# A change to a kernel

A Trainium2 kernel in raw Bass. Each change is traced through the code before it is run; then its result is given, and at the end why.

## The inputs

From the reference program:

~~~python
kernel_name = 'mk_early_fusion_d4_tok_img256_r4_555438'
~~~

The reference program's inputs, by name, type and shape:

~~~text
x: float32 [4, 1, 128, 512]
txt: float32 [4, 512, 64]
L0_tok_W: float32 [64, 64]
L0_tok_b: float32 [64]
L0_tok_pos_embed: float32 [1, 1024, 64]
L0_attn_Wq: float32 [64, 64]
L0_attn_bq: float32 [64]
L0_attn_Wk: float32 [64, 64]
L0_attn_bk: float32 [64]
L0_attn_Wv: float32 [64, 64]
L0_attn_bv: float32 [64]
L0_ffn_Wr: float32 [64, 8]
L0_ffn_br: float32 [8]
L0_ffn_W1: float32 [8, 64, 128]
L0_ffn_b1: float32 [8, 128]
L0_ffn_W2: float32 [8, 128, 64]
L0_ffn_b2: float32 [8, 64]
L0_ffn_gamma: float32 [64]
L0_ffn_beta: float32 [64]
L1_attn_w_qkv: float32 [192, 64]
L1_attn_b_qkv: float32 [192]
L1_attn_w_proj: float32 [64, 64]
L1_attn_b_proj: float32 [64]
L1_ffn_route_id: int32 [64]
L1_ffn_Wi: float32 [128, 64]
L1_ffn_bi: float32 [128]
L1_ffn_Wr: float32 [2, 16, 128, 128]
L1_ffn_br: float32 [2, 16, 128]
L1_ffn_Ws: float32 [2, 1, 128, 128]
L1_ffn_bs: float32 [2, 1, 128]
L1_ffn_Wo: float32 [64, 128]
L1_ffn_bo: float32 [64]
L2_attn_W: float32 [64, 64]
L2_attn_b: float32 [64]
L2_ffn_router_w: float32 [32, 64]
L2_ffn_router_b: float32 [32]
L2_ffn_W1: float32 [32, 64, 16]
L2_ffn_b1: float32 [32, 16]
L2_ffn_W2: float32 [32, 16, 64]
L2_ffn_b2: float32 [32, 64]
L3_attn_ln_gamma: float32 [64]
L3_attn_ln_beta: float32 [64]
L3_attn_Wq: float32 [64, 64]
L3_attn_bq: float32 [64]
L3_attn_Wk: float32 [64, 64]
L3_attn_bk: float32 [64]
L3_attn_Wv: float32 [64, 64]
L3_attn_bv: float32 [64]
L3_attn_Wpos: float32 [64, 64]
L3_attn_u_bias: float32 [4, 16]
L3_attn_v_bias: float32 [4, 16]
L3_attn_Wout: float32 [64, 64]
L3_attn_bout: float32 [64]
L3_ffn_ln1_w: float32 [64]
L3_ffn_ln2_w: float32 [64]
L3_ffn_wq: float32 [64, 64]
L3_ffn_wk: float32 [32, 64]
L3_ffn_wv: float32 [32, 64]
L3_ffn_wo: float32 [64, 64]
L3_ffn_router_w: float32 [8, 64]
L3_ffn_w1: float32 [8, 170, 64]
L3_ffn_w2: float32 [8, 64, 170]
L3_ffn_w3: float32 [8, 170, 64]
~~~

## The kernel

This version passes the check below. Parts that the changes do not touch are left out, as marked.

~~~python
import concourse.bass as bass
from concourse import mybir
from contextlib import ExitStack
import numpy as np
# ... lines 5 to 10 stand in the diff
B, D, P = 4, 64, 128
NP_, NT = 1024, 512
S = NP_ + NT
T = S // P
TP = NP_ // P
NB = S // 512
# ... lines 17 to 22 left out
HEADS, DH = 4, 16
E3, HC3 = 8, 85
TOPK = 64
# ... lines 26 to 28 left out
NEG = -4e30
# ... lines 30 to 32 left out
SIGNALS = {
# ... lines 34 to 58 left out
    "attn3a": {"queries_alone": 24, "probs_ready": 24, "pt_by_act": 48, "scores_ready": 24, "side_ready": 24,
        "pt_psum": 72, "ctx_ready": 24, "vec_step": 48, "side_read": 24, "max_ready": 24, "pt_by_vec": 24,
        "ctx_copied": 24},
    "rel3b": {"pool_step": 6, "rot_used": 6, "qv_ready": 6, "content_ready": 6, "q_psum": 6, "k_psum": 6,
        "rot_psum": 6, "k_copied": 6, "rot_ready": 6},
# ... lines 64 to 80 stand in the diff
        ("wr0", 65, E0), ("w1_0", 65, E0 * F0), ("w2_0", P, E0 * D), ("b2_0", P, E0 * D), ("gamma0", P, D), ("beta0", P, D),
        ("q1", 65, D), ("k1", 65, D), ("v1", 65, D), ("proj1", 65, D),
        ("wi1", 65, HID1), ("ws1", P, 2 * HID1), ("bs1", P, 2), ("wo1", P, D), ("bo1", P, D),
        ("w2a", 65, D), ("rw2", 65, E2), ("w1_2", P, C2 * P), ("w2_2", P, C2 * D), ("b2_2", P, D),
# ... lines 85 to 93 stand in the diff
for _name, _rows, _cols in const_layout():
    CONST_AT[_name] = (_rows, _at, _cols)
# ... lines 96 to 101 stand in the diff
        names = ["phase_left", "res_free"] + sorted({n for p in SIGNALS.values() for n in p})
# ... lines 103 to 109 left out
        return sum(SIGNALS[p].get(name, 0) for p in phases[:phases.index(phase)])
    def ended(self, phase):
        return (self.phases(phase).index(phase) + 1) * ENGINES
    def end_pass(self, eng, passes):
        eng.drain().then_inc(self.pass_ended, 1)
# ... lines 115 to 124 left out
class Phase:
    def __init__(self, ledger, name):
        self.led, self.name, self.mine = ledger, name, {}
    def mark(self, name):
        self.mine[name] = self.mine.get(name, 0) + 1
        seen = self.led.seen.setdefault(self.name, {})
        seen[name] = seen.get(name, 0) + 1
        return self.led.sems[name], 1
    def after(self, name, k):
        return self.led.sems[name], self.led.before(self.name, name) + k
    def own(self, name):
        return self.after(name, self.mine[name])
    def leave(self, eng):
        eng.drain().then_inc(self.led.sems["phase_left"], 1)
        eng.wait_ge(self.led.sems["phase_left"], self.led.ended(self.name))
PLAN = [
    ["embed", "attn0", "mean0"],
    ["route0"],
    ["moe0", "qkv1", "attn1", "moe1", "sim2", "attn2", "moe2", "rel3a", "attn3a", "rel3b", "attn3b",
# ... lines 144 to 159 stand in the diff
        sq = sb("sq", [P, T, D])
        ctxt = sb("ctxt", [P, T, D])
        res = sb("res", [P, T, D])
        v = sb("v", [P, T, D])
        hall = sb("hall", [P, B, T * D])
        xt = sb("xt", [P, S])
# ... lines 166 to 176 stand in the diff
        rowsum = sb("rowsum", [P, 48])
        qz = sb("qz", [P, HEADS, 2, P])
        rinv = sb("rinv", [P, 48])
# ... lines 180 to 195 left out
        ps = ctx.enter_context(nc.psum_tensor("ps", [P, 8, 512], F32))
        xp = qup[0:65, 0, 0:NP_]
        txt_in = qup[:, 1, 0:(T - TP) * D].rearrange("p (t d) -> p t d", d=D)
        prob = big[:, 0:2 * S].rearrange("p (s n) -> p s n", s=2)
# ... lines 200 to 207 left out
        qt = qlo[:, 0, :]
        kt = qlo[:, 1, :]
# ... lines 210 to 217 stand in the diff
        xx = big[:, 4608:4608 + T * P].rearrange("p (t r d) -> p t r d", r=2, d=D)
        def K(name):
            rows, at, cols = CONST_AT[name]
            return cst[0:rows, at:at + cols]
# ... lines 222 to 228 stand in the diff
        cand_left = spare[:, n_cand:2 * n_cand]
# ... lines 230 to 234 left out
        led = Ledger(nc, ctx)
        def dsem(name):
            return ctx.enter_context(nc.semaphore(name))
        consts_in = dsem("consts_in")
        patches_in = dsem("patches_in")
# ... lines 240 to 246 stand in the diff
                eng.wait_ge(*ph.own("vec_step"))
            return link
        def pool_chain(ph, pool):
            def link(ins):
                ins.then_inc(*ph.mark("pool_step"))
                pool.wait_ge(*ph.own("pool_step"))
# ... lines 253 to 257 left out
        def norm_vec(ph, dve, src, dst, n, centre=True, eps=LN_EPS):
# ... lines 259 to 288 left out
                nc.gpsimd.tensor_tensor(st[:, 4, t], st[:, 3, t], K("half")[:, t], ALU.pow).then_inc(*ph.mark("rstd_ready"))
# ... lines 290 to 293 left out
        def ready_vec(ph, dve, name="normed"):
            nc.vector.tensor_copy(st[:, 15, 0:1], st[:, 4, 0:1]).then_inc(*ph.mark(name))
        def transpose_pe(ph, src, banks, width=D):
# ... lines 297 to 300 left out
        def transpose_act(ph, act, dst, banks, n0=0, width=D):
# ... lines 302 to 304 left out
        def rows_pe(ph, w, src, banks, name, n=D):
# ... lines 306 to 357 left out
        def stack_act(ph, act):
            transpose_act(ph, act, xt, [0, 1, 2])
            for i, (hd, j, w) in enumerate(stack_blocks()):
                act.wait_ge(*ph.after("stack_psum", i + 1))
                nc.scalar.activation((q_stack, k_stack)[w][:, hd, 512 * j:512 * (j + 1)].bitcast(F32R), ps[:, 3 + i % 5, :],
                                     ACT.Identity, scale=(float(32 ** -0.5), 1.0)[w]).then_inc(*ph.mark("high_ready"))
        def stack_vec(ph, dve):
            for i, (hd, j, w) in enumerate(stack_blocks()):
                dve.wait_ge(*ph.after("high_ready", i + 1))
                for a, b in (((64, 128),), ((32, 64), (96, 128)))[w]:
                    part = (q_stack, k_stack)[w][a:b, hd, 512 * j:512 * (j + 1)]
                    ins = nc.vector.scalar_tensor_tensor(part.bitcast(F32R), ps[a:b, 3 + i % 5, :],
                                                         (float(32 ** -0.5), 1.0)[w], part, ALU.mult, ALU.subtract)
                ins.then_inc(*ph.mark("low_ready"))
            for i in range(2):
# ... lines 373 to 379 stand in the diff
            return sum(groups(kind, q) for _, q in units_of(kind)[:u])
        def slot_of(kind, u):
            return 0 if kind == "attn2" else u % 2
# ... lines 383 to 399 stand in the diff
            link = pool_chain(ph, pool)
            for u, (hd, q) in enumerate(units_of(kind)):
                slot, rows = head_rows(kind, hd)
                if u >= 2:
                    pool.wait_ge(*ph.after("side_ready" if kind.startswith("attn3") else "scores_ready", u - 1))
                src = qlo[rows, hd % 2, :] if kind.startswith("attn3") else qt[rows, :]
                nc.gpsimd.tensor_copy(qz[rows, slot, u % 2, :], src[:, q * P:(q + 1) * P]).then_inc(*ph.mark("queries_alone"))
                pool.wait_ge(*ph.own("queries_alone"))
        def attn_pe(ph, pe, kind):
            units = units_of(kind)
            def scores(u, j):
# ... lines 411 to 415 left out
                bank = ps[:, 3 * (u % 2) + j, :]
# ... lines 417 to 513 left out
            eng.wait_ge(*ph.after("pt_psum", before_groups(kind, u) + g + 1))
# ... lines 515 to 517 left out
        def attn_act(ph, act, kind):
            units = units_of(kind)
            def exps(u):
                q = units[u][1]
                n = tiles(kind, q) * P
                if kind == "attn2":
                    act.wait_ge(*ph.after("sparse_ready", u + 1))
                    src, bias = sparse, 0.0
                else:
                    act.wait_ge(*ph.after("max_ready", u + 1))
                    src = ps[:, 3 * (u % 2):3 * (u % 2) + NB, :].rearrange("p b n -> p (b n)")[:, 0:n]
                    bias = negmax[:, u:u + 1]
                if kind == "attn2" and u >= 1:
# ... lines 531 to 538 stand in the diff
                if u >= 2:
                    act.wait_ge(*ph.after("sparse_ready", u - 1))
                nc.scalar.copy(row_copy[u % 2], ps[:, 3 * (u % 2):3 * (u % 2) + NB, :].rearrange("p b n -> p (b n)"))\
                    .then_inc(*ph.mark("row_copied"))
            if kind == "attn2":
                copy_row(0)
                copy_row(1)
            else:
                exps(0)
            for u in range(len(units)):
                if kind == "attn2":
                    if u + 2 < len(units):
                        copy_row(u + 2)
                    exps(u)
                for g in range(groups(kind, units[u][1])):
                    if copier(kind, g) == "pt_by_act":
                        copy_group(ph, act, kind, u, g, nc.scalar.copy)
                    if g == 0 and u + 1 < len(units) and kind != "attn2" and not kind.startswith("attn3"):
                        exps(u + 1)
                if u + 1 < len(units) and kind.startswith("attn3"):
                    exps(u + 1)
        def attn_vec(ph, dve, kind, dest):
# ... lines 561 to 576 left out
            def place_side(u):
                hd, q = units[u]
                flat = ps[:, 3 * (u % 2):3 * (u % 2) + NB, :].rearrange("p b n -> p (b n)")
                dve.wait_ge(*ph.after("scores_ready", u + 1))
# ... lines 581 to 586 left out
                dve.wait_ge(*ph.own("side_read"))
            def maxima(u):
                hd, q = units[u]
                n = tiles(kind, q) * P
# ... lines 591 to 599 stand in the diff
                    def beside(step):
                        if ahead and step == 4:
# ... lines 602 to 605 left out
                    src = cand[u % 2]
                    for r in range(TOPK // 8):
                        nc.vector.max(top8[:, r, :], src).then_inc(*ph.mark("vec_step"))
                        k = ph.mine["vec_step"]
                        beside(2 * r)
                        dve.wait_ge(*ph.after("vec_step", k))
                        nc.vector.match_replace(cand_left, top8[:, r, :], src, -4.0).then_inc(*ph.mark("vec_step"))
# ... lines 613 to 615 left out
                        src = cand_left
# ... lines 617 to 627 left out
                    with dve.If(any_row > 0):
                        src = row
                        for r in range(TOPK // 8):
                            nc.vector.max(top8[:, r, :], src)
                            dve.drain()
                            nc.vector.match_replace(sparse, top8[:, r, :], src, -4.0)
                            dve.drain()
                            src = sparse
                        nc.vector.scalar_tensor_tensor(sparse, sparse, -3.0, row, ALU.is_lt, ALU.mult)
# ... lines 637 to 649 stand in the diff
                    candidates(0, i)
                dve.wait_ge(*ph.own("cand_step"))
# ... lines 652 to 656 left out
            for u in range(len(units)):
# ... lines 658 to 670 left out
                dve.wait_ge(*ph.after("probs_ready", u + 1))
# ... lines 672 to 677 stand in the diff
            def put(u, hd, q, o, r):
                return nc.vector.tensor_scalar(ctxt[:, q, w * hd:w * hd + w], o, r, None, ALU.mult)
            return put
# ... lines 681 to 693 left out
        def _(sp):
# ... lines 695 to 701 stand in the diff
            sp.dma_start(kup[0:D, 0, :], pe_up).then_inc(consts_in, 16)
            sp.dma_start(kup[0:D, 1, :], pe_up).then_inc(consts_in, 16)
            def load_tokens(b):
                sp.dma_start(xp, patches[bass.ds(b, 1), :, :].rearrange("a p n -> (a p) n")).then_inc(patches_in, 16)
                sp.dma_start(txt_in, txt[bass.ds(b, 1), :, :].rearrange("a (t p) d -> (a p) t d", p=P)).then_inc(patches_in, 16)
# ... lines 707 to 740 left out
        def _(pool):
# ... lines 742 to 754 left out
            with pool.Fori(0, B) as b:
# ... lines 756 to 771 left out
                nc.gpsimd.tensor_tensor(st[:, 4, :], st[:, 3, :], K("half")[:, T:2 * T], ALU.pow).then_inc(*ph.mark("rstd_ready"))
# ... lines 773 to 777 left out
                for half, name in enumerate(("rel3a", "rel3b")):
# ... lines 779 to 786 left out
                    for i in range(2 * NB):
# ... lines 788 to 794 left out
                        pool.wait_ge(*ph.own("rot_used"))
                    ph.leave(pool)
                    ph = Phase(led, "attn3" + "ab"[half])
                    attn_pool(ph, pool, "attn3" + "ab"[half])
                    ph.leave(pool)
# ... lines 800 to 817 stand in the diff
                led.end_pass(pool, b + (B + 2))
        @block.scalar
        def _(act):
# ... lines 821 to 837 left out
            with act.Fori(0, B) as b:
# ... lines 839 to 886 left out
                for half, name in enumerate(("rel3a", "rel3b")):
# ... lines 888 to 891 left out
                    for i in range(2 * NB):
                        s, j = i // NB, i % NB
                        hd = 2 * half + s
                        bank, cols = 4 * (i % 2), slice(512 * j, 512 * (j + 1))
# ... lines 896 to 898 left out
                        nc.scalar.activation(qv[0:DH, i % 2, :], ps[0:DH, bank, :], ACT.Identity,
                                             bias=bias3[0:DH, hd:hd + 1], scale=0.125).then_inc(*ph.mark("qv_ready"))
                        if half == 0 and i == 0:
                            act.wait_ge(*ph.after("upper_cleared", 1))
                        for content in (qlo, qup):
                            ins = nc.scalar.activation(content[64:80, s, cols], ps[64:80, bank, :], ACT.Identity,
                                                       bias=bias3[64:80, hd:hd + 1], scale=0.125)
# ... lines 906 to 908 left out
                    attn_act(ph, act, "attn3" + "ab"[half])
                    ph.leave(act)
# ... lines 911 to 921 stand in the diff
                transpose_act(ph, act, xt, [0, 1, 2], n0=NB)
                for j in range(NB):
                    nc.scalar.copy(x_high[:, 512 * j:512 * (j + 1)].bitcast(F32R), ps[:, j, :]).then_inc(*ph.mark("high_ready"))
                act.wait_ge(*ph.after("exp_in", 1))
                nc.scalar.activation(lg[:, 1, :], lg[:, 0, :], ACT.Exp).then_inc(*ph.mark("exp_out"))
# ... lines 927 to 931 left out
                ph.leave(act)
# ... lines 933 to 941 stand in the diff
                ins.then_inc(*ph.mark("emb_psum"))
# ... lines 943 to 948 left out
                pe.wait_ge(*ph.after("normed", 1))
# ... lines 950 to 958 left out
            with pe.Fori(0, B) as b:
# ... lines 960 to 1091 left out
                pe.wait_ge(*ph.after("xt_copied", NB))
                rows_pe(ph, W("wout3"), xt, [3, 4], "proj_psum")
                pe.wait_ge(*ph.after("normed", 1))
# ... lines 1095 to 1114 stand in the diff
                pe.wait_ge(*ph.after("xt_copied", NB))
                rows_pe(ph, W("wo4"), xt, [3, 4], "proj_psum")
                pe.wait_ge(*ph.after("normed", 1))
                transpose_pe(ph, xx.rearrange("p t r d -> p t (r d)"), [0, 1, 2], width=P)
                pe.wait_ge(*ph.after("xt_copied", 2 * NB))
# ... lines 1120 to 1134 left out
                for n in range(NB * E3):
                    j, e = n // E3, n % E3
                    for c in range(2):
# ... lines 1138 to 1142 left out
                        for k, name in enumerate(("gate_psum", "up_psum")):
                            at = (k * E3 * 2 + 2 * e + c) * HC3
# ... lines 1145 to 1155 left out
        def _(dve):
# ... lines 1157 to 1163 stand in the diff
            nc.vector.tensor_copy(experts[0:D, :].bitcast(F32R), experts_in[0:D, :])
            for rows in (xt[D:P, :], mean_t[D:P, :], w1s[D:P, :, :], klo[D:P, :, :], kup[D:P, :, :], qz[:, :, :, :]):
                nc.vector.memset(rows, 0.0)
            nc.vector.drain()
# ... lines 1168 to 1229 left out
            with dve.Fori(0, B) as b:
# ... lines 1231 to 1287 left out
                nc.vector.tensor_reduce(st[:, 3, :], sq[:, :, :], AX.X, ALU.add).then_inc(*ph.mark("var_ready"))
# ... lines 1289 to 1353 left out
                for i in range(2):
                    dve.wait_ge(*ph.after("proj_psum", i + 1))
                    link(nc.vector.tensor_tensor(h[:, 6 * i:6 * i + 6, :], rows_bank([3, 4], i), h[:, 6 * i:6 * i + 6, :], ALU.add))
                norm_vec(ph, dve, h[:, :, :], y[:, :, :], 1)
# ... lines 1358 to 1375 stand in the diff
                for i in range(2):
                    dve.wait_ge(*ph.after("proj_psum", i + 1))
                    ins = nc.vector.tensor_tensor(y[:, 6 * i:6 * i + 6, :], rows_bank([3, 4], i), y[:, 6 * i:6 * i + 6, :], ALU.add)
                ins.then_inc(*ph.mark("proj_read"))
                dve.wait_ge(*ph.own("proj_read"))
                norm_vec(ph, dve, y[:, :, :], x[:, :, :], 1, centre=False, eps=RMS_EPS)
                for half in range(2):
                    link(nc.vector.tensor_tensor(xx[:, :, half, :], x[:, :, :], per_token(K("rms2")), ALU.mult))
                ready_vec(ph, dve)
                link(nc.vector.tensor_tensor(y[:, :, :], y[:, :, :], h[:, :, :], ALU.add))
                for j in range(NB):
                    cols = slice(512 * j, 512 * (j + 1))
# ... lines 1388 to 1438 left out
                        mix(n // E3 - 1)
# ... lines 1440 to 1445 stand in the diff
    i = np.arange(P)
    c["ident"] = np.eye(P)
# ... lines 1448 to 1468 left out
    for hd in range(HEADS):
# ... lines 1470 to 1507 left out
    for hd in range(HEADS):
# ... lines 1509 to 1522 left out
    turned = np.concatenate([np.arange(DH // 2, DH), np.arange(DH // 2)])
# ... lines 1524 to 1535 left out
    for name, (rows, at, cols) in CONST_AT.items():
        assert c[name].shape == (rows, cols), (name, c[name].shape)
        part = c[name]
# ... lines 1539 to 1557 left out
~~~

## The check

Each version is built for the chip and then run in the instruction-level simulator with its race detector on. The run must end, and the outputs must be finite and agree with the reference within bounds. A version can fail by a data race, a semaphore race, a deadlock, NaN or inf, wrong values, a read of memory that it has not written, or a refusal by the build. The simulator fills memory that was never written with NaN and refuses most reads of bytes that still belong to an earlier tile.

## Change 1, to the kernel above

~~~diff
--- before.py
+++ after.py
@@ -5,6 +5,7 @@
 F32 = mybir.dt.float32
 I32 = mybir.dt.int32
 F32R = mybir.dt.float32r
+BF16 = mybir.dt.bfloat16
 ALU = mybir.AluOpType
 ACT = mybir.ActivationFunctionType
 AX = mybir.AxisListType
@@ -64,17 +65,19 @@
     "attn3b": {"queries_alone": 24, "probs_ready": 24, "pt_by_act": 48, "scores_ready": 24, "side_ready": 24,
         "pt_psum": 72, "ctx_ready": 24, "vec_step": 48, "side_read": 24, "max_ready": 24, "pt_by_vec": 24,
         "ctx_copied": 24},
-    "rope4": {"rstd_ready": 4, "rope_used": 6, "xt_copied": 6, "xt_psum": 6, "proj_psum": 2, "v_psum": 1,
-        "rope_psum": 6, "vec_step": 21, "var_ready": 4, "normed": 1, "rope_ready": 6},
-    "attn4": {"queries_alone": 48, "probs_ready": 48, "pt_by_act": 48, "scores_ready": 48, "pt_psum": 96,
-        "ctx_ready": 48, "vec_step": 144, "max_ready": 48, "ctx_copied": 48, "pt_by_vec": 48},
+    "rope4": {"rstd_ready": 4, "xt_copied": 6, "xt_psum": 6, "proj_psum": 2, "qkv_psum": 3, "turned_ready": 3,
+        "high_ready": 3, "low_ready": 3, "spread_ready": 3, "stack_psum": 18, "stack_by_act": 9, "stack_by_vec": 9, "rows_cleared": 4,
+        "vec_step": 24, "var_ready": 4, "normed": 1},
+    "attn4": {"part_ready": 64, "part_read": 64, "shift_ready": 3, "shift_psum": 3, "shift_by_act": 6, "shift_by_vec": 6,
+        "cross_psum": 96, "cross_done": 96, "sums_ready": 3, "sums_copied": 3, "turn_psum": 3, "ctx_written": 3,
+        "vec_step": 7},
     "moe4": {"rstd_ready": 2, "xt_copied": 6, "high_ready": 3, "exp_out": 1, "silu_ready": 48, "xt_psum": 6,
         "proj_psum": 2, "logit_psum": 1, "gate_psum": 48, "up_psum": 48, "down_psum": 24, "proj_read": 1,
         "vec_step": 54, "var_ready": 2, "normed": 1, "low_ready": 3, "exp_in": 1, "gated": 48, "mixed": 12},
 }
 def const_layout():
     return [
-        ("ident", P, P), ("mask_low", P, P), ("mask_line", P, P + 1), ("mask_future", P, P), ("neg", P, 1),
+        ("ident", P, P), ("mask_low", P, P), ("mask_line", P, P + 1),
         ("mean", P, P), ("half", P, 2 * T), ("iota8", P, 8), ("iota32", P, 32),
         ("tok_w", 65, D), ("pos", P, TP * D),
         ("q0", 65, D), ("k0", 65, D), ("v0", 65, D),
@@ -85,9 +88,10 @@
         ("gamma3", P, D), ("beta3", P, D), ("wq3", 64, HEADS * 80), ("bq3", 80, HEADS), ("uv3", 80, HEADS),
         ("v3", 65, D), ("wk3", 65, HEADS * DH), ("wpos3", DH, HEADS * 2 * D), ("wout3", 65, D),
         ("rot_c", 64, S), ("rot_s", 64, S),
-        ("rms1", P, D), ("rms2", P, D), ("wq4", 64, 2 * P), ("wk4", 64, 2 * P), ("wv4", 64, 32), ("wo4", 64, D),
-        ("rope_c", P, S), ("rope_s", P, S),
+        ("rms1", P, D), ("rms2", P, D), ("wo4", 64, D),
         ("rt4", 64, E3), ("w2_4", HC3, E3 * 2 * D), ("w1_4", P, E3 * 2 * HC3), ("w3_4", P, E3 * 2 * HC3),
+        ("rope_c", P, S), ("rope_s", P, S), ("wq4", 64, 2 * P), ("wk4", 64, 2 * P), ("wv4", 64, 32),
+        ("mask_future", P, P), ("neg", P, 1),
     ]
 CONST_AT = {}
 _at = 0
@@ -96,6 +100,7 @@
     _at += _cols
 CONST_COLS = _at
 EXPERT_AT = CONST_AT["w1_4"][1]
+SETUP_AT = CONST_AT["rope_c"][1]
 class Ledger:
     def __init__(self, nc, ctx):
         self.nc, self.seen = nc, {}
@@ -144,16 +149,16 @@
      "rope4", "attn4", "moe4"],
 ]
 def units_of(kind):
-    heads = {"attn0": [0], "attn1": [0, 1], "attn2": [0], "attn3a": [0, 1], "attn3b": [2, 3], "attn4": [0, 1, 2, 3]}[kind]
+    heads = {"attn0": [0], "attn1": [0, 1], "attn2": [0], "attn3a": [0, 1], "attn3b": [2, 3]}[kind]
     return [(h, q) for h in heads for q in range(T)]
 def build(nc, consts, patches, txt, route, w_route, pe_low, pe_up, out):
     with ExitStack() as ctx:
         def sb(name, shape, dt=F32):
             return ctx.enter_context(nc.sbuf_tensor(name, shape, dt))
         cst = sb("cst", [P, EXPERT_AT])
-        with nc.sbuf_tensor("experts_in", [P, CONST_COLS - EXPERT_AT], F32) as experts_in:
+        with nc.sbuf_tensor("experts_in", [P, SETUP_AT - EXPERT_AT], F32) as experts_in:
             pass
-        experts = sb("experts", [P, CONST_COLS - EXPERT_AT])
+        experts = sb("experts", [P, SETUP_AT - EXPERT_AT])
         h = sb("h", [P, T, D])
         x = sb("x", [P, T, D])
         y = sb("y", [P, T, D])
@@ -166,11 +171,18 @@
         with nc.sbuf_tensor("qlo", [P, 2, S], F32) as qlo, nc.sbuf_tensor("qup", [P, 2, S], F32) as qup:
             pass
         q_stack = sb("q_stack", [P, 2, S])
+        q_more = sb("q_more", [P, 2, S])
         k_stack = sb("k_stack", [P, 2, S])
         x_high, x_low = q_stack[:, 0, :], q_stack[:, 1, :]
         klo = sb("klo", [P, 2, S])
         kup = sb("kup", [P, 2, S])
         big = sb("big", [P, 4 * S])
+        setup_in = big
+        rope_t = sb("rope_t", [P, 2, T, DH])
+        w_qkv4 = sb("w_qkv4", [P, P])
+        row_max = sb("row_max", [P, 2, 16])
+        ident_b = sb("ident_b", [P, P], BF16)
+        future_b = sb("future_b", [P, P], BF16)
         rw = sb("rw", [P, 2, NG, HID1 + 1])
         st = sb("st", [P, 16, T])
         negmax = sb("negmax", [P, 48])
@@ -210,8 +222,12 @@
         qv = big[:, 0:2 * 512].rearrange("p (s n) -> p s n", s=2)
         rt1 = big[0:D, 1024:2048].rearrange("p (s n) -> p s n", s=2)
         rt2 = big[0:D, 2048:3072].rearrange("p (s n) -> p s n", s=2)
-        rp1 = big[:, 0:S]
-        rp2 = big[:, S:2 * S]
+        turned = big[:, 0:T * 96].rearrange("p (t e d) -> p t e d", e=6, d=DH)
+        crossed = big[:, T * 96:(T + 4) * 96].rearrange("p (t e d) -> p t e d", e=6, d=DH)
+        halves = big[:, (T + 4) * 96:(5 * T + 4) * 96].rearrange("p (t e w d) -> p t e w d", e=6, w=4, d=DH)
+        weight = big[:, 0:8 * 512].rearrange("p (s n) -> p s n", s=8)
+        sums = big[:, 8 * 512:9 * 512]
+        shift = sq[:, 0:8, :].rearrange("p (t u) d -> p t (u d)", u=2)
         sg = big[0:HC3, 0:1024].rearrange("p (s n) -> p s n", s=2)
         hh = big[0:HC3, 1024:1024 + 2048].rearrange("p (s c n) -> p s c n", s=2, c=2)
         moe_w = big[:, 4096:4096 + 512]
@@ -222,7 +238,9 @@
         def W(name):
             _, at, cols = CONST_AT[name]
             return cst[:, at:at + cols]
+        STACK_BANKS = (0, 1, 2, 3, 7)
         ident = K("ident")
+        v4 = v[:, :, :].rearrange("p t (g d) -> p t g d", g=2)
         wsi = K("ws1").rearrange("p (l n) -> p l n", l=2)
         spare = ctxt[:, :, :].rearrange("p t d -> p (t d)")
         n_cand = CHUNKS * PER_CHUNK
@@ -240,7 +258,9 @@
         route_in = dsem("route_in")
         weights_in = dsem("weights_in")
         stored = dsem("stored")
-        CONST_DMAS = 16 * 7
+        tables_psum = dsem("tables_psum")
+        tables_copied = dsem("tables_copied")
+        CONST_DMAS = 16 * 8
         def chain(ph, eng):
             def link(ins):
                 ins.then_inc(*ph.mark("vec_step"))
@@ -373,7 +393,7 @@
                 dve.wait_ge(*ph.after("v_psum", i + 1))
                 nc.vector.tensor_copy(v[:, 6 * i:6 * i + 6, :], rows_bank([1, 2], i))
         def tiles(kind, q):
-            return q + 1 if kind == "attn4" else T
+            return T
         def groups(kind, q):
             return -(-tiles(kind, q) // 4)
         def before_groups(kind, u):
@@ -383,17 +403,17 @@
         def early(kind):
             return kind in ("attn0", "attn1")
         def copier(kind, g):
-            return "pt_by_vec" if kind != "attn2" and (g == 1 or (g == 2 and kind == "attn4")) else "pt_by_act"
+            return "pt_by_vec" if kind != "attn2" and g == 1 else "pt_by_act"
         def copied(kind, u, g):
             name = copier(kind, g)
             last = sum(copier(kind, i) == name for i in range(g + 1))
             return name, last + sum(copier(kind, i) == name for _, q in units_of(kind)[:u] for i in range(groups(kind, q)))
         def context_of(kind, hd):
-            w, at = {"attn0": (D, 0), "attn1": (32, 32 * hd), "attn2": (D, 0), "attn4": (DH, DH * (hd // 2))}.get(
+            w, at = {"attn0": (D, 0), "attn1": (32, 32 * hd), "attn2": (D, 0)}.get(
                 kind, (DH, DH * hd))
             return ps[:, 7, 448 + at:448 + at + w]
         def alone(kind):
-            return kind == "attn4" or kind.startswith("attn3")
+            return kind.startswith("attn3")
         def head_rows(kind, hd):
             return (2, slice(64, 80)) if kind.startswith("attn3") else (hd, slice(32 * hd, 32 * hd + 32))
         def attn_pool(ph, pool, kind):
@@ -531,8 +551,7 @@
                     act.wait_ge(*ph.after("pt_psum", before_groups(kind, u)))
                 elif u >= 2:
                     act.wait_ge(*ph.after("pt_psum", before_groups(kind, u - 1)))
-                scale = 0.25 if kind == "attn4" else 1.0
-                nc.scalar.activation(prob[:, slot_of(kind, u), 0:n], src, ACT.Exp, bias=bias, scale=scale,
+                nc.scalar.activation(prob[:, slot_of(kind, u), 0:n], src, ACT.Exp, bias=bias,
                                      accum_out=rowsum[:, u:u + 1]).then_inc(*ph.mark("probs_ready"))
             def copy_row(u):
                 act.wait_ge(*ph.after("scores_ready", u + 1))
@@ -591,9 +610,6 @@
                 flat = ps[:, 3 * (u % 2):3 * (u % 2) + NB, :].rearrange("p b n -> p (b n)")
                 if kind != "attn2":
                     dve.wait_ge(*ph.after("scores_ready", u + 1))
-                if kind == "attn4":
-                    link(nc.vector.copy_predicated(flat[:, q * P:(q + 1) * P], K("mask_future").bitcast(I32),
-                                                   K("neg").to_broadcast([P, P])))
                 if kind == "attn2":
                     row, cand_c = row_copy[u % 2], cand[u % 2].rearrange("p (c k) -> p c k", c=CHUNKS)
                     ahead = u + 1 < len(units)
@@ -637,13 +653,8 @@
                         dve.drain()
                     nc.vector.tensor_copy(limit, last).then_inc(*ph.mark("sparse_ready"))
                     return
-                if kind == "attn4":
-                    link(nc.vector.tensor_reduce(st[:, 14, u % T:u % T + 1], flat[:, 0:n], AX.X, ALU.max, negate=True))
-                    nc.vector.tensor_scalar(negmax[:, u:u + 1], st[:, 14, u % T:u % T + 1], 0.25, None, ALU.mult)\
-                        .then_inc(*ph.mark("max_ready"))
-                else:
-                    nc.vector.tensor_reduce(negmax[:, u:u + 1], flat[:, 0:n], AX.X, ALU.max, negate=True)\
-                        .then_inc(*ph.mark("max_ready"))
+                nc.vector.tensor_reduce(negmax[:, u:u + 1], flat[:, 0:n], AX.X, ALU.max, negate=True)\
+                    .then_inc(*ph.mark("max_ready"))
             if kind == "attn2":
                 dve.wait_ge(*ph.after("row_copied", 1))
                 for i in range(CAND_OPS):
@@ -672,6 +683,154 @@
                 link(nc.vector.reciprocal(rinv[:, u:u + 1], rowsum[:, u:u + 1]))
                 dve.wait_ge(*ph.after("ctx_ready", u + 1))
                 dest(u, hd, q, context_of(kind, hd), rinv[:, u:u + 1]).then_inc(*ph.mark("ctx_copied"))
+        def q4(e):
+            return (q_stack, q_more)[e // 2][:, e % 2, :]
+        def k4(g):
+            return k_stack[:, g, :]
+        def parts4(jb):
+            return [(hd, 4 * jb + i, lo, min(lo + 8, 4 * jb + i + 1))
+                    for i in range(4) for hd in range(HEADS) for lo in range(0, 4 * jb + i + 1, 8)]
+        def parts_before(jb):
+            return sum(len(parts4(i)) for i in range(jb))
+        def steps4(jb):
+            return 4 * (jb + 1)
+        def cross_before(jb):
+            return sum(HEADS * steps4(i) for i in range(jb))
+        def reach(jb, kt):
+            return max(0, kt - 4 * jb) * P
+        def causal_pe(ph, pe):
+            def part(jb, i):
+                hd, q, lo, hi = parts4(jb)[i]
+                n = parts_before(jb) + i
+                if n >= 2:
+                    pe.wait_ge(*ph.after("part_read", n - 1))
+                for j in range(lo, hi, 4):
+                    end = min(j + 4, hi)
+                    bank = ps[:, 2 * (n % 2) + (j - lo) // 4, 0:(end - j) * P]
+                    last = end == q + 1
+                    ins = nc.tensor.matmul(bank, q4(hd)[0:66, q * P:(q + 1) * P].bitcast(F32R),
+                                           k4(hd // 2)[0:66, j * P:end * P].bitcast(F32R), start=True, stop=not last,
+                                           skip_group_check=True)
+                    if last:
+                        ins = nc.tensor.matmul(bank[:, (q - j) * P:(q - j + 1) * P], ident_b[:, :], future_b[:, :],
+                                               start=False, stop=True, skip_group_check=True)
+                ins.then_inc(*ph.mark("part_ready"))
+            def shifts(jb):
+                pe.wait_ge(*ph.after("shift_ready", jb + 1))
+                if jb >= 2:
+                    pe.wait_ge(*ph.after("ctx_written", jb - 1))
+                for i in range(4):
+                    ins = nc.tensor.matmul(ps[:, 4, i * P:(i + 1) * P], shift[:, i, :], ident, start=True, stop=True)
+                ins.then_inc(*ph.mark("shift_psum"))
+            def cross(jb, kt, hd):
+                n = cross_before(jb) + HEADS * kt + hd
+                off = reach(jb, kt)
+                if kt == 0 and hd == 0:
+                    pe.wait_ge(*ph.after("shift_by_act", 2 * (jb + 1)))
+                    pe.wait_ge(*ph.after("shift_by_vec", 2 * (jb + 1)))
+                if n >= 2:
+                    pe.wait_ge(*ph.after("cross_done", n - 1))
+                bank = ps[:, 5 + n % 2, :]
+                edge = kt >= 4 * jb
+                ins = nc.tensor.matmul(bank[:, off:512], k4(hd // 2)[0:66, kt * P:(kt + 1) * P].bitcast(F32R),
+                                       q4(hd)[0:66, 512 * jb + off:512 * (jb + 1)].bitcast(F32R), start=True, stop=not edge,
+                                       skip_group_check=True)
+                if edge:
+                    ins = nc.tensor.matmul(bank[:, off:off + P], future_b[:, :], ident_b[:, :], start=False, stop=True,
+                                           skip_group_check=True)
+                ins.then_inc(*ph.mark("cross_psum"))
+            def weigh(jb, kt):
+                n = cross_before(jb) + HEADS * kt
+                off = reach(jb, kt)
+                if kt == 0 and jb >= 1:
+                    pe.wait_ge(*ph.after("sums_copied", jb))
+                pe.wait_ge(*ph.after("cross_done", n + HEADS))
+                for hd in range(HEADS):
+                    ins = nc.tensor.matmul(ps[32 * hd:32 * hd + 32, 7, off:512], v4[:, kt, hd // 2, :],
+                                           weight[:, (n + hd) % 8, off:512], start=(kt == 0), stop=(kt == steps4(jb) - 1))
+                if kt == steps4(jb) - 1:
+                    ins.then_inc(*ph.mark("sums_ready"))
+            def turn_back(jb):
+                pe.wait_ge(*ph.after("sums_copied", jb + 1))
+                if jb + 1 < NB:
+                    pe.wait_ge(*ph.after("shift_by_act", 2 * (jb + 2)))
+                    pe.wait_ge(*ph.after("shift_by_vec", 2 * (jb + 2)))
+                for i in range(4):
+                    ins = nc.tensor.transpose(ps[:, 4, i * P:(i + 1) * P], sums[:, i * P:(i + 1) * P], ident)
+                ins.then_inc(*ph.mark("turn_psum"))
+            for i in range(len(parts4(0))):
+                part(0, i)
+            shifts(0)
+            for jb in range(NB):
+                ahead = len(parts4(jb + 1)) if jb + 1 < NB else 0
+                for kt in range(steps4(jb)):
+                    for hd in range(HEADS):
+                        cross(jb, kt, hd)
+                    if kt == 0 and jb > 0:
+                        turn_back(jb - 1)
+                    for i in range(ahead * kt // steps4(jb), ahead * (kt + 1) // steps4(jb)):
+                        part(jb + 1, i)
+                    if kt > 0:
+                        weigh(jb, kt - 1)
+                weigh(jb, steps4(jb) - 1)
+                if jb + 1 < NB:
+                    shifts(jb + 1)
+            turn_back(NB - 1)
+        def causal_act(ph, act):
+            def shift_rows(jb):
+                act.wait_ge(*ph.after("shift_psum", jb + 1))
+                for hd in (0, 1):
+                    nc.scalar.copy(q4(hd)[64:66, 512 * jb:512 * (jb + 1)].bitcast(F32R), ps[32 * hd:32 * hd + 2, 4, :])\
+                        .then_inc(*ph.mark("shift_by_act"))
+            shift_rows(0)
+            for jb in range(NB):
+                for kt in range(steps4(jb)):
+                    off = reach(jb, kt)
+                    for hd in range(HEADS):
+                        n = cross_before(jb) + HEADS * kt + hd
+                        act.wait_ge(*ph.after("cross_psum", n + 1))
+                        nc.scalar.activation(weight[:, n % 8, off:512], ps[:, 5 + n % 2, off:512], ACT.Exp)\
+                            .then_inc(*ph.mark("cross_done"))
+                if jb + 1 < NB:
+                    shift_rows(jb + 1)
+                act.wait_ge(*ph.after("sums_ready", jb + 1))
+                if jb >= 1:
+                    act.wait_ge(*ph.after("turn_psum", jb))
+                nc.scalar.copy(sums, ps[:, 7, :]).then_inc(*ph.mark("sums_copied"))
+        def causal_vec(ph, dve):
+            link = chain(ph, dve)
+            def give(jb):
+                dve.wait_ge(*ph.after("turn_psum", jb + 1))
+                out4 = ps[:, 4, :].rearrange("p (t e d) -> p t e d", t=4, e=HEADS)
+                scale = rinv[:, 0:16].rearrange("p (t e) -> p t e", e=HEADS)
+                link(nc.vector.reciprocal(scale, out4[:, :, :, DH]))
+                nc.vector.tensor_tensor(ctxt[:, 4 * jb:4 * jb + 4, :].rearrange("p t (e d) -> p t e d", e=HEADS),
+                                        out4[:, :, :, 0:DH], scale.unsqueeze(3).to_broadcast([P, 4, HEADS, DH]), ALU.mult)\
+                    .then_inc(*ph.mark("ctx_written"))
+            for jb in range(NB):
+                for i, (hd, q, lo, hi) in enumerate(parts4(jb)):
+                    n = parts_before(jb) + i
+                    dve.wait_ge(*ph.after("part_ready", n + 1))
+                    unit = 4 * (q % 4) + hd
+                    src = ps[:, 2 * (n % 2):2 * (n % 2) + 2, :].rearrange("p b n -> p (b n)")[:, 0:(hi - lo) * P]
+                    ins = nc.vector.tensor_reduce(row_max[:, lo // 8, unit:unit + 1], src, AX.X, ALU.max)
+                    ins.then_inc(*ph.mark("part_read"))
+                dve.wait_ge(*ph.own("part_read"))
+                if 4 * jb + 1 > 8 - 1:
+                    link(nc.vector.tensor_tensor(row_max[:, 0, :], row_max[:, 0, :], row_max[:, 1, :], ALU.max))
+                if jb >= 1:
+                    dve.wait_ge(*ph.after("shift_psum", jb))
+                pair = shift[:, :, :].rearrange("p t (e c) -> p (t e) c", e=HEADS)
+                link(nc.vector.tensor_scalar(pair[:, :, 0].bitcast(F32R), row_max[:, 0, :], -1.0, None, ALU.mult))
+                nc.vector.scalar_tensor_tensor(pair[:, :, 1].bitcast(F32R), row_max[:, 0, :], -1.0, pair[:, :, 0],
+                                               ALU.mult, ALU.subtract).then_inc(*ph.mark("shift_ready"))
+                dve.wait_ge(*ph.after("shift_psum", jb + 1))
+                for hd in (2, 3):
+                    nc.vector.tensor_copy(q4(hd)[64:66, 512 * jb:512 * (jb + 1)].bitcast(F32R), ps[32 * hd:32 * hd + 2, 4, :])\
+                        .then_inc(*ph.mark("shift_by_vec"))
+                if jb >= 1:
+                    give(jb - 1)
+            give(NB - 1)
         def add_to_h(u, hd, q, o, r):
             return nc.vector.scalar_tensor_tensor(h[:, q, :], o, r, h[:, q, :], ALU.mult, ALU.add)
         def to_ctxt(w):
@@ -695,7 +854,8 @@
             half = EXPERT_AT // 2
             sp.dma_start(cst[:, 0:half], consts[:, 0:half]).then_inc(consts_in, 16)
             sp.dma_start(cst[:, half:EXPERT_AT], consts[:, half:EXPERT_AT]).then_inc(consts_in, 16)
-            sp.dma_start(experts_in[:, :], consts[:, EXPERT_AT:CONST_COLS]).then_inc(consts_in, 16)
+            sp.dma_start(experts_in[:, :], consts[:, EXPERT_AT:SETUP_AT]).then_inc(consts_in, 16)
+            sp.dma_start(setup_in[:, 0:CONST_COLS - SETUP_AT], consts[:, SETUP_AT:CONST_COLS]).then_inc(consts_in, 16)
             sp.dma_start(route_sb[:, :], route).then_inc(route_in, 16)
             for s in range(2):
                 sp.dma_start(klo[0:D, s, :], pe_low).then_inc(consts_in, 16)
@@ -800,18 +960,20 @@
                 ph = Phase(led, "rope4")
                 norm_pool(ph, pool, 1)
                 norm_pool(ph, pool, 2)
-                for i in range(2 * NB):
-                    j = i // 2
-                    dst = (qt, kt)[i % 2]
-                    cols = slice(512 * j, 512 * (j + 1))
-                    pool.wait_ge(*ph.after("rope_ready", i + 1))
-                    nc.gpsimd.tensor_tensor(dst[:, cols], rp1[:, (i % 2) * 512:(i % 2) * 512 + 512],
-                                            rp2[:, (i % 2) * 512:(i % 2) * 512 + 512], ALU.add).then_inc(*ph.mark("rope_used"))
-                    pool.wait_ge(*ph.own("rope_used"))
+                for rows, what in ((q_stack[64:66, :, :], 0.0), (q_more[64:66, :, :], 0.0), (k_stack[64:66, :, :], 1.0),
+                                   (v4[:, :, :, DH:DH + 1], 1.0)):
+                    nc.gpsimd.memset(rows, what).then_inc(*ph.mark("rows_cleared"))
+                    pool.wait_ge(*ph.own("rows_cleared"))
+                for j in range(NB):
+                    ts = slice(4 * j, 4 * j + 4)
+                    pool.wait_ge(*ph.after("low_ready", j + 1))
+                    nc.gpsimd.tensor_copy(halves[:, ts, 0:HEADS, 2:4, :].rearrange("p t e w d -> p t e (w d)"),
+                                          halves[:, ts, 0:HEADS, 0:2, :].rearrange("p t e w d -> p t e (w d)"))
+                    nc.gpsimd.tensor_copy(halves[:, ts, HEADS:6, 2, :], halves[:, ts, HEADS:6, 1, :])
+                    nc.gpsimd.tensor_copy(halves[:, ts, HEADS:6, 3, :], halves[:, ts, HEADS:6, 0, :])\
+                        .then_inc(*ph.mark("spread_ready"))
                 ph.leave(pool)
-                ph = Phase(led, "attn4")
-                attn_pool(ph, pool, "attn4")
-                ph.leave(pool)
+                Phase(led, "attn4").leave(pool)
                 ph = Phase(led, "moe4")
                 norm_pool(ph, pool, 1)
                 ph.leave(pool)
@@ -911,11 +1073,19 @@
                 ph = Phase(led, "rope4")
                 transpose_act(ph, act, xt, [0, 1, 2])
                 transpose_act(ph, act, xt, [0, 1, 2], n0=NB)
-                act.wait_ge(*ph.after("v_psum", 1))
-                nc.scalar.copy(v[:, :, 0:32], ps[:, 3, 0:T * 32].rearrange("p (t d) -> p t d", d=32))
+                for j in range(NB):
+                    act.wait_ge(*ph.after("turned_ready", j + 1))
+                    nc.scalar.copy(halves[:, 4 * j:4 * j + 4, :, 0, :].bitcast(F32R), turned[:, 4 * j:4 * j + 4, :, :])\
+                        .then_inc(*ph.mark("high_ready"))
+                for i in range(0, 6 * NB, 2):
+                    j, e = i // 6, i % 6
+                    act.wait_ge(*ph.after("stack_psum", i + 1))
+                    dst = q4(e) if e < HEADS else k4(e - HEADS)
+                    nc.scalar.activation(dst[0:64, 512 * j:512 * (j + 1)].bitcast(F32R), ps[0:64, STACK_BANKS[i % 5], :],
+                                         ACT.Identity, scale=0.25 if e < HEADS else 1.0).then_inc(*ph.mark("stack_by_act"))
                 ph.leave(act)
                 ph = Phase(led, "attn4")
-                attn_act(ph, act, "attn4")
+                causal_act(ph, act)
                 ph.leave(act)
                 ph = Phase(led, "moe4")
                 transpose_act(ph, act, xt, [0, 1, 2])
@@ -933,9 +1103,15 @@
                 led.end_pass(act, b + (B + 2))
         @block.tensor
         def _(pe):
+            pe.wait_ge(consts_in, CONST_DMAS)
+            for k in range(2):
+                for t in range(T):
+                    ins = nc.tensor.transpose(ps[:, 1 + k, t * DH:(t + 1) * DH], setup_in[0:DH, k * S + t * P:k * S + (t + 1) * P],
+                                              ident[0:DH, 0:DH])
+            ins.then_inc(tables_psum, 1)
+            pe.wait_ge(tables_copied, 1)
             with pe.Fori(0, B) as b:
                 ph = Phase(led, "embed")
-                pe.wait_ge(consts_in, CONST_DMAS)
                 pe.wait_ge(patches_in, 32 * (b + 1))
                 for t in range(TP):
                     ins = nc.tensor.matmul(ps[:, 0, t * D:(t + 1) * D], xp[:, t * P:(t + 1) * P], K("tok_w"), start=True, stop=True)
@@ -1095,20 +1271,24 @@
                 transpose_pe(ph, x, [0, 1, 2])
                 pe.wait_ge(*ph.after("xt_copied", 2 * NB))
                 for t in range(T):
-                    ins = nc.tensor.matmul(ps[:, 3, t * 32:(t + 1) * 32], xt[:, t * P:(t + 1) * P], W("wv4"), start=True, stop=True)
-                ins.then_inc(*ph.mark("v_psum"))
-                for i in range(2 * NB):
-                    j, w = i // 2, ("wq4", "wk4")[i % 2]
-                    bank = 4 + 2 * (i % 2)
-                    if i >= 2:
-                        pe.wait_ge(*ph.after("rope_ready", i - 1))
-                    for r in range(2):
-                        ins = nc.tensor.matmul(ps[:, bank + r, :], W(w)[:, r * P:(r + 1) * P], xt[:, 512 * j:512 * (j + 1)],
-                                               start=True, stop=True)
-                    ins.then_inc(*ph.mark("rope_psum"))
+                    ins = nc.tensor.matmul(ps[:, 4 + t // 4, (t % 4) * P:(t % 4 + 1) * P], xt[:, t * P:(t + 1) * P], w_qkv4[:, :],
+                                           start=True, stop=True)
+                    if t % 4 == 3:
+                        ins.then_inc(*ph.mark("qkv_psum"))
+                for i in range(6 * NB):
+                    j, e = i // 6, i % 6
+                    if e == 0:
+                        pe.wait_ge(*ph.after("spread_ready", j + 1))
+                    if i >= 5:
+                        k = i - 5
+                        pe.wait_ge(*ph.after(("stack_by_act", "stack_by_vec")[k % 2], k // 2 + 1))
+                    for t in range(4):
+                        ins = nc.tensor.transpose(ps[0:64, STACK_BANKS[i % 5], t * P:(t + 1) * P],
+                                                  halves[:, 4 * j + t, e, :, :].rearrange("p w d -> p (w d)"), ident)
+                    ins.then_inc(*ph.mark("stack_psum"))
                 ph.leave(pe)
                 ph = Phase(led, "attn4")
-                attn_pe(ph, pe, "attn4")
+                causal_pe(ph, pe)
                 ph.leave(pe)
                 ph = Phase(led, "moe4")
                 transpose_pe(ph, ctxt, [0, 1, 2])
@@ -1157,7 +1337,20 @@
             dve.wait_ge(consts_in, CONST_DMAS)
             for layer in range(2):
                 nc.vector.tensor_tensor(wsi[:, layer, :], wsi[:, layer, :], ident, ALU.add)
-            rough = big[:, 0:CONST_COLS - EXPERT_AT]
+            nc.vector.memset(w_qkv4[:, :], 0.0)
+            nc.vector.tensor_copy(ident_b[:, :], ident)
+            nc.vector.tensor_scalar(future_b[:, :], setup_in[:, 2 * S + 544:2 * S + 544 + P].bitcast(I32), NEG, None, ALU.mult)
+            nc.vector.drain()
+            at = 2 * S
+            for n, (heads, step, to) in enumerate(((HEADS, 1, 0), (2, 2, 64))):
+                w = setup_in[0:64, at + 256 * n:at + 256 * n + P].rearrange("p (e z) -> p e z", z=32 * step)
+                nc.vector.tensor_copy(w_qkv4[0:64, to:to + DH * heads].rearrange("p (e d) -> p e d", d=DH), w[:, :, 0:DH])
+            nc.vector.tensor_copy(w_qkv4[0:64, 96:P], setup_in[0:64, at + 512:at + 544])
+            dve.wait_ge(tables_psum, 1)
+            for k in range(2):
+                nc.vector.tensor_copy(rope_t[:, k, :, :], ps[:, 1 + k, 0:T * DH].rearrange("p (t d) -> p t d", d=DH))
+            dve.drain().then_inc(tables_copied, 1)
+            rough = big[:, 0:SETUP_AT - EXPERT_AT]
             nc.vector.tensor_copy(rough.bitcast(F32R), experts_in[:, :])
             nc.vector.drain()
             nc.vector.tensor_tensor(experts[D:P, :].bitcast(F32R), experts_in[D:P, :], rough[D:P, :], ALU.subtract)
@@ -1358,18 +1551,38 @@
                 norm_vec(ph, dve, y[:, :, :], x[:, :, :], 2, centre=False, eps=RMS_EPS)
                 link(nc.vector.tensor_tensor(x[:, :, :], x[:, :, :], per_token(K("rms1")), ALU.mult))
                 ready_vec(ph, dve)
-                for i in range(2 * NB):
-                    j = i // 2
-                    bank, o, cols = 4 + 2 * (i % 2), (i % 2) * 512, slice(512 * j, 512 * (j + 1))
-                    dve.wait_ge(*ph.after("rope_psum", i + 1))
-                    if i >= 2:
-                        dve.wait_ge(*ph.after("rope_used", i - 1))
-                    nc.vector.tensor_tensor(rp1[:, o:o + 512], ps[:, bank, :], K("rope_c")[:, cols], ALU.mult)
-                    nc.vector.tensor_tensor(rp2[:, o:o + 512], ps[:, bank + 1, :], K("rope_s")[:, cols], ALU.mult)\
-                        .then_inc(*ph.mark("rope_ready"))
+                dve.wait_ge(*ph.after("rows_cleared", 4))
+                for j in range(NB):
+                    ts = slice(4 * j, 4 * j + 4)
+                    dve.wait_ge(*ph.after("qkv_psum", j + 1))
+                    rows = ps[:, 4 + j, :].rearrange("p (t e d) -> p t e d", t=4, d=DH)
+                    both = [P, 4, 6, DH]
+                    if j >= 1:
+                        dve.wait_ge(*ph.after("turned_ready", j))
+                    nc.vector.tensor_tensor(turned[:, ts, :, :], rows[:, :, 0:6, :],
+                                            rope_t[:, 0, ts, :].unsqueeze(2).to_broadcast(both), ALU.mult)
+                    half = DH // 2
+                    for a in (0, half):
+                        o = half - a
+                        nc.vector.tensor_tensor(crossed[:, :, :, a:a + half], rows[:, :, 0:6, o:o + half],
+                                                rope_t[:, 1, ts, a:a + half].unsqueeze(2).to_broadcast([P, 4, 6, half]), ALU.mult)
+                    link(nc.vector.tensor_copy(v4[:, ts, :, 0:DH], rows[:, :, 6:8, :]))
+                    nc.vector.tensor_tensor(turned[:, ts, :, :], turned[:, ts, :, :], crossed[:, :, :, :], ALU.add)\
+                        .then_inc(*ph.mark("turned_ready"))
+                for j in range(NB):
+                    ts = slice(4 * j, 4 * j + 4)
+                    dve.wait_ge(*ph.after("high_ready", j + 1))
+                    nc.vector.tensor_tensor(halves[:, ts, :, 1, :].bitcast(F32R), turned[:, ts, :, :], halves[:, ts, :, 0, :],
+                                            ALU.subtract).then_inc(*ph.mark("low_ready"))
+                for i in range(1, 6 * NB, 2):
+                    j, e = i // 6, i % 6
+                    dve.wait_ge(*ph.after("stack_psum", i + 1))
+                    dst = q4(e) if e < HEADS else k4(e - HEADS)
+                    nc.vector.tensor_scalar(dst[0:64, 512 * j:512 * (j + 1)].bitcast(F32R), ps[0:64, STACK_BANKS[i % 5], :],
+                                            0.25 if e < HEADS else 1.0, None, ALU.mult).then_inc(*ph.mark("stack_by_vec"))
                 ph.leave(dve)
                 ph = Phase(led, "attn4")
-                attn_vec(ph, dve, "attn4", to_ctxt(DH))
+                causal_vec(ph, dve)
                 ph.leave(dve)
                 ph = Phase(led, "moe4")
                 link = chain(ph, dve)
@@ -1440,6 +1653,9 @@
                 mix(NB - 1)
                 ph.leave(dve)
                 led.end_pass(dve, b + (B + 2))
+        assert all(led.seen.get(p, {}) == SIGNALS[p] for p in SIGNALS), [
+            (p, n, SIGNALS[p].get(n), led.seen.get(p, {}).get(n)) for p in SIGNALS
+            for n in {*SIGNALS[p], *led.seen.get(p, {})} if SIGNALS[p].get(n) != led.seen.get(p, {}).get(n)]
         return led
 def _tables():
     c = {}
~~~

### Trace

1. The hunks, in order.
 - BF16 is added. The `SIGNALS` entries for `rope4` and `attn4` are rewritten, and `rope_c/s`, `wq4/wk4/wv4`, `mask_future` and `neg` move behind `SETUP_AT`.
 - `q_more`, `rope_t`, `w_qkv4`, `row_max`, `ident_b` and `future_b` are new, and `setup_in` is a name for `big`.
 - New views of `big`: `turned`, `crossed`, `halves`, `weight`, `sums`. `shift` views `sq`, and `v4` views `v`.
 - `CONST_DMAS` becomes 16*8, with semaphores `tables_psum` and `tables_copied`. The `attn4` cases leave the shared helpers.
 - `causal_pe`, `causal_act` and `causal_vec` are new: banks 0-3 parts, 4 shift/turn, 5-6 cross, 7 sums.
 - SP, Pool, ACT, PE and DVE bodies for setup and `rope4` change, and a signal-count assert is added.

2. Setup DMAs: two for `cst`, one `experts_in`, one `setup_in`, four for `klo/kup`, so 8 × 16 matches. The setup block is 3072+544+128+1 = 3745 columns, inside the 6144 of `big`. The mask offset `2 * S + 544` equals 3072+256+256+32.

3. Space: `cst` loses 3745*4 = 14980 bytes. The additions are 12288 (`q_more`) + 1536 + 512 + 128 + 256 + 256 = 14976. Net growth is negative, by 4 bytes before padding.

4. Does `rough` overwrite `big` while PE reads `setup_in`? DVE waits `tables_psum` 1 first, copies banks 1 and 2, and drains before `rough`. PE waits `tables_copied` 1 before its loop. The `w_qkv4` memset is drained before the partial copies. Closed.

5. Mask values: `future_b` is the I32 view times -4e30. The old `copy_predicated` used the same I32 view, but the encoding stands in left-out table lines. Integer 1 gives -4e30, finite in bf16. The printed lines do not decide more.

6. `rope4` buffers: `turned` 0..1152, `crossed` 1152..1536, `halves` 1536..6144, disjoint and ending exactly at 4*S. For j=0, DVE writes `turned` and `crossed`, then `link(...)` on the `v4` copy waits for a later instruction on the strict FIFO, and the add follows. For j=1 it waits `turned_ready` 1 before rewriting `crossed`. ACT writes the high part, DVE the low after `high_ready`, Pool spreads after `low_ready`, PE transposes after `spread_ready`.

7. Stack banks: 18 blocks over (0,1,2,3,7). i=5 waits k=0, `stack_by_act` 1; i=6 waits k=1, `stack_by_vec` 1; i=17 waits k=12, `stack_by_act` 7. Each frees the bank reused. The marks are 9 and 9, matching. The moved `q_more` takes the address of the former `qup`, into which `load_tokens` writes; the SP loop that times later loads is left out, so nothing is concluded.

8. `attn4` parts: 16 + 16 + 32 = 64, as in `SIGNALS`. Part n=2 waits `part_read` 1 before reusing banks 0-1, and n=63 waits 62. For q=8 the parts are 0..8 and 8..9, with the mask only where `end == q + 1`. `vec_step`: three `tensor_scalar`, one combine at jb=2, three reciprocals = 7.

9. Cross and weight: the total is 4*(4+8+12) = 96. n=2 waits `cross_done` 1. Slot `n % 8` is rewritten at tile kt only after cross kt, issued behind weigh kt-2. The Trainium skill's TensorE page says matmuls complete in program order, so the increment covers that read. Bank 7 is re-opened only after `sums_copied` jb. The `start` flag per head clears one quadrant, so the four heads do not disturb each other.

10. Shift rows: `pair` has stride 32 over 16 units, putting high and low of head hd at partitions 32*hd and 32*hd+1 after the matmul. ACT reads quadrants 0 and 1 of bank 4 while DVE reads 2 and 3. The Trainium skill's PSUM page says different quadrants of a bank may be accessed together.

11. Who reuses bank 4, in PE order: shifts(0), shifts(1), turn_back(0), shifts(2), turn_back(1), turn_back(2).
 - shifts(1): cross(0,0,0) had waited `shift_by_act` 2 and `shift_by_vec` 2. Closed.
 - turn_back(0): waits `sums_copied` 1 and both shift counts at 4. Closed.
 - shifts(2): `if jb >= 2` waits `ctx_written` 1, so give(0) has read the bank. Closed.
 - turn_back(1): waits `sums_copied` 2 and shift counts 6. Closed.

12. turn_back(2): does anything make it wait for give(1)? Its only own wait is `sums_copied` 3, because `if jb + 1 < NB` is 3 < 3, false. give(1) on DVE waits `turn_psum` 2, then reads all 128 partitions of `ps[:, 4, :]` in the reciprocal and in the multiply, and marks `ctx_written` 2. PE would have to wait for `ctx_written` 2 before writing bank 4 again.

13. Could an indirect path supply it? After turn_back(1), in jb=2 `ahead` is 0, so PE issues no part and waits on no `part_read`. The remaining waits are `cross_done`, given by ACT after `cross_psum`; `sums_copied` 2 in weigh(2,0), also ACT; and `sums_copied` 3. ACT for jb=2 waits `cross_psum`, `sums_ready` 3 and `turn_psum` 2. None waits on DVE after its `shift_by_vec` 6, and that mark precedes give(1). No edge from give(1) to turn_back(2) exists. The only wait on `ctx_written` in the program is in shifts(2), value 1.

14. The consequence: PE transposes write bank 4, all four quadrants, while DVE's reads of the same bytes are ordered only by time. Many cross matmuls usually separate them, so values might come out right, but the accesses are unordered. In the opposite direction, give(2) waits `turn_psum` 3 and is ordered.

15. Deadlock check: DVE at jb=1 reaches `shift_psum` 2 after shifts(1), copies, then give(0) follows PE's turn_back(0), which needs only `sums_copied` 1 and those copies. PE's part(2, i) then finds DVE free. No cycle.

16. Weighing: deadlock and counts close, while the mask encoding and token-load timing rest on left-out lines. The definite fault is the write-after-read on PSUM bank 4 between turn_back(2) and give(1), present in every pass. The race detector is expected to report it.

Verdict before the run: it fails with a data race (chance of passing: 10 in 100).

### Result

The version failed with a data race.

~~~text
PsumBankConflict: PSUM bank conflict (core 0): PE WRITE(ps) and the earlier DVE READ(ps) both use PSUM bank 4, partitions 0-31, and nothing orders them: the earlier instruction is DVE instruction #2044 and engine PE is only synchronized with DVE instructions through #2042.
Prior Instruction I-12729 : DVE TensorTensor wait:S[vec_step]>=545 out=[dt.float32@ctxt_set+256:[[768, 128], [1, 256]]] in=[dt.float32@ps_set+2048:[[4096, 128], [32, 16], [1, 16]], dt.float32@rinv_set:[[48, 128], [1, 16], [0, 16]]] op=AluOpType.mult  update:S[ctx_written]++1
Current Instruction I-7972 :  PE Matmult wait:S[sums_copied]>=3 out=[dt.float32@ps_set+2048:[[4096, 128], [1, 128]]] in=[dt.float32@cst_set:[[10683, 128], [1, 128]], dt.float32@big_set+4096:[[6144, 128], [1, 128]]] start_tensor_calc=True stop_tensor_calc=True is_transpose=True tile_size=(128, 128) tile_position=(0, 0) 
~~~

## Trying a fix

Step 12 found this: the PE write waiting `sums_copied` >= 3 is `turn_back(2)`, i = 0, at `ps_set+2048`, bank 4; DVE #2044 is the multiply of `give(1)`, marking `ctx_written`. `turn_back(jb)` must wait for `ctx_written` jb before writing; placed there, every later turn is covered.

~~~diff
--- before.py
+++ after.py
@@ -753,4 +753,6 @@
             def turn_back(jb):
                 pe.wait_ge(*ph.after("sums_copied", jb + 1))
+                if jb >= 1:
+                    pe.wait_ge(*ph.after("ctx_written", jb))
                 if jb + 1 < NB:
                     pe.wait_ge(*ph.after("shift_by_act", 2 * (jb + 2)))
~~~

The multiply of `give(1)` now ends before `turn_back(2)` writes bank 4. In `turn_back(1)` the wait repeats the one in `shifts(2)`. No cycle arises: `give(1)` needs only `turn_psum` 2 and `shift_psum` 3, both issued earlier on PE. No mark or buffer changes, so counts and space stay. The remaining risk is a second fault hidden behind this one, in values, later phases or the left-out token-load timing. Chance of passing: 82 in 100.

The patched version passed the check.

The run confirms that the order from `give(1)` to `turn_back(2)` was what the check lacked, and no second fault showed; the patched version was not run on a chip. The patch cures the fault. In `turn_back(1)` the new wait repeats one already met, so it adds no order there. Only the overlap of the last turn with `give(1)` is given up; no other place needs mending in the printed lines.

## Why change 1 failed

The deciding rule comes from the Trainium skill's PSUM page: accesses of two engines to one bank and quadrant must be ordered. On a chip the overlap raises a collision error and can spoil the read. Whether the timing makes them overlap was not run; the missing order is real. Before the change `attn4` went through `attn_pe` and `attn_vec`, where waits in left-out lines likely guarded this bank.

The trace in hindsight. Steps 12 and 13 decided it, and both hold: step 12 names the bank and the missing wait, and step 13 rules out an indirect edge through ACT or `part_read`. Recounted and right: 64 parts, 96 cross steps, 7 `vec_step`, 14980 bytes removed against 14976 added. Step 7 words one thing wrongly: `q_more` is new, not moved, and `k_stack` is the buffer that moves to make room for it. Step 5 rested on the mask encoding and step 7 on the token-load timing, both in left-out lines. The patched version keeps both and passes, which settles them for the simulator, and likewise the deadlock check of step 15. Step 14's remark that values might come out right was not run.

To carry over. When a software-pipelined loop reuses a PSUM bank, list its writers in issue order through the last trip, and check that each is ordered after the previous reader, by a wait on its signal or through a chain of other waits, above all where the producer that carried that wait has stopped.
